# A change to a kernel

A Trainium2 kernel in Tile. Each change is traced through the code before it is run; then its result is given, and at the end why.

## The kernel

This version passes the check below.

~~~python
from contextlib import ExitStack
import concourse.bass as bass
import concourse.tile as tile
from concourse import mybir
from concourse.bass import ts
from concourse.masks import make_identity
from concourse._compat import with_exitstack
F32 = mybir.dt.float32
AF = mybir.ActivationFunctionType
ALU = mybir.AluOpType
AX = mybir.AxisListType
P = 128
EPS = 1e-5
NEG = -1e30
@with_exitstack
def kernel_body(ctx: ExitStack, tc: tile.TileContext, a: dict, out: bass.AP):
    nc = tc.nc
    x = a["x"]
    B, T, D = x.shape
    NT = B * T
    KC = D // P
    SUP = 512
    NS = NT // SUP
    Q = SUP // P
    GRP = 2048
    NG = NT // GRP
    GB = GRP // T
    SG = GRP // SUP
    H1 = a["W1T"].shape[1]
    HC = H1 // P
    NL = a["WihT"].shape[0]
    G4 = a["WihT"].shape[2]
    NM = G4 // P
    assert T == 64 and D == 256 and NT % GRP == 0
    def rows(t):
        return t.rearrange("b t d -> (b t) d").rearrange("(s q p) d -> s p q d", p=P, q=Q)
    x_r, out_r = rows(x), rows(out)
    const = ctx.enter_context(tc.tile_pool(name="const", bufs=1))
    psum = ctx.enter_context(tc.tile_pool(name="psum", bufs=8, space=bass.MemoryType.PSUM))
    dram = ctx.enter_context(tc.tile_pool(name="dram", bufs=1, space=bass.MemoryType.DRAM))
    hpool = ctx.enter_context(tc.tile_pool(name="hpool", bufs=1))
    def other_end(name, bufs):
        scope = ExitStack()
        return scope, scope.enter_context(tc.tile_pool(name=name, bufs=bufs, side="right"))
    last, hlast = other_end("hlast", 1)
    lstm_weights, lw = other_end("lw", 2)
    graph_weights, first = other_end("first", 1)
    def bank():
        return psum.tile([P, 512], F32, tag="ps", name="ps")
    def load_const(name, src, shape, pool=const):
        t = pool.tile(shape, F32, tag=name, name=name)
        nc.scalar.dma_start(t, src)
        return t
    def row_bcast(name, src, n, pool=const):
        t = pool.tile([P, n], F32, tag=name, name=name)
        nc.scalar.dma_start(t, bass.AP(tensor=src.tensor, offset=src.offset, ap=[[0, P], [1, n]]))
        return t
    def weight(name, src, pool=const):
        k, m = src.shape
        return load_const(name, src.rearrange("(c p) m -> p c m", p=P), [P, k // P, m], pool)
    ident = const.tile([P, P], F32, tag="ident", name="ident")
    make_identity(nc, ident)
    ones = const.tile([P, P], F32, tag="ones", name="ones")
    nc.gpsimd.memset(ones, 1.0)
    mhalf = const.tile([P, 8], F32, tag="mhalf", name="mhalf")
    nc.gpsimd.memset(mhalf, -0.5)
    def block_diag(name, src):
        t = const.tile([P, P], F32, tag=name, name=name)
        nc.vector.memset(t, 0.0)
        for r in range(0, P, T):
            nc.scalar.dma_start(t[r : r + T, r : r + T], src)
        return t
    adj_bd = block_diag("adj_bd", a["adj"])
    adjT_bd = block_diag("adjT_bd", a["adjT"])
    wg0 = weight("wg0", a["Wg0"], first)
    bg0 = row_bcast("bg0", a["bg0"], D, first)
    wg1 = weight("wg1", a["Wg1"], first)
    bg1 = load_const("bg1", a["bg1"], [P, KC], first)
    bih = load_const("bih", a["bih"], [P, NL, NM])
    bhh = load_const("bhh", a["bhh"], [P, NL, NM])
    w1 = weight("w1", a["W1T"])
    w2 = weight("w2", a["W2T"])
    bn1 = load_const("bn1", a["bn1"], [P, 3, HC])
    bn2 = load_const("bn2", a["bn2"], [P, 3, KC])
    wqk = const.tile([P, KC, D], F32, tag="wqk", name="wqk")
    wvo = const.tile([P, KC, D], F32, tag="wvo", name="wvo")
    lbias = const.tile([P, NL, NM], F32, tag="lbias", name="lbias")
    nc.vector.tensor_add(lbias, bih, bhh)
    rs_col = const.tile([P, 1], F32, tag="rs_col", name="rs_col")
    nc.vector.reduce_sum(rs_col, adj_bd, axis=AX.X)
    rsb = first.tile([P, D], F32, tag="rsb", name="rsb")
    nc.vector.tensor_scalar_mul(rsb, bg0, rs_col)
    rs_row = first.tile([P, P], F32, tag="rs_row", name="rs_row")
    ps = bank()
    nc.tensor.matmul(ps[:, :P], ones, adjT_bd, start=True, stop=True)
    nc.vector.tensor_copy(rs_row, ps[:, :P])
    ahT = const.tile([P, P], F32, tag="ahT", name="ahT")
    scr = first.tile([P, P], F32, tag="scr", name="scr")
    deg = const.tile([P, 4], F32, tag="deg", name="deg")
    nc.vector.tensor_add(scr, adj_bd, ident)
    nc.vector.reduce_sum(deg[:, 0:1], scr, axis=AX.X)
    nc.vector.tensor_mul(scr, scr, ident)
    nc.vector.reduce_sum(deg[:, 1:2], scr, axis=AX.X)
    nc.vector.tensor_add(ahT, adjT_bd, ident)
    nc.vector.reduce_sum(deg[:, 2:3], ahT, axis=AX.X)
    nc.vector.tensor_add(deg[:, 0:1], deg[:, 0:1], deg[:, 2:3])
    nc.vector.tensor_sub(deg[:, 0:1], deg[:, 0:1], deg[:, 1:2])
    nc.gpsimd.tensor_tensor(deg[:, 3:4], deg[:, 0:1], mhalf[:, 0:1], ALU.pow)
    dd = first.tile([P, P], F32, tag="dd", name="dd")
    nc.vector.tensor_scalar_mul(dd, ident, deg[:, 3:4])
    ps = bank()
    nc.tensor.matmul(ps[:, :P], ones, dd, start=True, stop=True)
    nc.vector.scalar_tensor_tensor(ahT, ahT, deg[:, 3:4], ps[:, :P], op0=ALU.mult, op1=ALU.mult)
    adj3 = const.tile([P, 3, P], F32, tag="adj3", name="adj3")
    nc.vector.tensor_mul(adj3[:, 0, :], adjT_bd, ident)
    nc.gpsimd.affine_select(adj3[:, 1, :], adjT_bd, pattern=[[-1, P]], base=0, channel_multiplier=1,
                            compare_op=ALU.is_gt, fill=0.0)
    nc.gpsimd.affine_select(adj3[:, 2, :], adjT_bd, pattern=[[1, P]], base=0, channel_multiplier=-1,
                            compare_op=ALU.is_gt, fill=0.0)
    smask = const.tile([P, P], F32, tag="smask", name="smask")
    nc.gpsimd.affine_select(smask, adj_bd, pattern=[[-1, P]], base=0, channel_multiplier=1,
                            compare_op=ALU.is_ge, fill=NEG)
    nc.vector.memset(smask[T:P, 0:T], NEG)
    def bcast_q(t):
        return t[:, None, :].to_broadcast([P, Q, t.shape[1]])
    def layernorm_relu(pool, src, tag="ln_h", bufs=None):
        st = pool.tile([P, Q, 6], F32, tag="ln_st", name="ln_st")
        mv = pool.tile([P, Q, 2], F32, tag="ln_mv", name="ln_mv")
        rn = pool.tile([P, 2, Q], F32, tag="ln_rn", name="ln_rn")
        h = pool.tile([P, Q, D], F32, tag=tag, name=tag, bufs=bufs)
        for q in range(Q):
            nc.vector.bn_stats(st[:, q, :], src[:, q, :])
            nc.vector.bn_aggr(mv[:, q, :], st[:, q, :])
        nc.vector.tensor_scalar_add(rn[:, 0, :], mv[:, :, 1], EPS)
        nc.gpsimd.tensor_tensor(rn[:, 0, :], rn[:, 0, :], mhalf[:, :Q], ALU.pow)
        nc.vector.scalar_tensor_tensor(rn[:, 1, :], mv[:, :, 0], -1.0, rn[:, 0, :],
                                       op0=ALU.mult, op1=ALU.mult)
        for q in range(Q):
            nc.scalar.activation(h[:, q, :], src[:, q, :], AF.Relu,
                                 bias=rn[:, 1, q : q + 1], scale=rn[:, 0, q : q + 1])
        return h
    def aggregate(pool, h, mT, tag):
        g = pool.tile([P, KC, SUP], F32, tag=tag, name=tag)
        for c in range(KC):
            p_ = bank()
            for q in range(Q):
                nc.tensor.matmul(p_[:, ts(q, P)], h[:, q, ts(c, P)], mT, start=True, stop=True)
            nc.vector.tensor_copy(g[:, c, :], p_)
        return g
    def to_token_major(src, add, dst):
        for q2 in range(0, Q, 2):
            p_ = bank().rearrange("p (q d) -> p q d", q=2)
            for q in range(2):
                for c in range(KC):
                    nc.tensor.transpose(p_[:, q, ts(c, P)], src(c, q2 + q), ident)
            nc.vector.tensor_add(dst[:, q2 : q2 + 2, :], add[:, q2 : q2 + 2, :], p_)
    hbuf = [(hpool if g < NG else hlast).tile([P, KC, GRP], F32, tag=f"hT{g}", name=f"hT{g}")
            for g in range(NG + 1)]
    hT = hbuf[1:]
    def place(s):
        return hbuf[s // SG], (s % SG) * SUP
    def graphs(s, c):
        v = hT[s // SG][:, c, :].rearrange("p (t b) -> p b t", b=GB)
        b = (s % SG) * (SUP // T)
        return v[:, b : b + SUP // T, :]
    def pipelined(gens, skew):
        gens, live, r = list(gens), [], 0
        with tc.manual_schedule():
            while gens or live:
                if gens and r % skew == 0:
                    live.insert(0, gens.pop(0))
                live = [g for g in live if next(g, "end") != "end"]
                r += 1
    with tc.tile_pool(name="pa", bufs=2) as pa, tc.tile_pool(name="pax", bufs=3) as pax:
        def graph_part(s):
            xt = pax.tile([P, Q, D], F32, tag="xt", name="xt")
            nc.sync.dma_start(xt, x_r[s])
            h = layernorm_relu(pa, xt)
            yield
            g0 = aggregate(pa, h, adjT_bd, "g0")
            yield
            h1 = pa.tile([P, Q, D], F32, tag="h1", name="h1")
            for q2 in range(0, Q, 2):
                p_ = bank().rearrange("p (q d) -> p q d", q=2)
                for q in range(2):
                    for c in range(KC):
                        nc.tensor.matmul(p_[:, q, :], g0[:, c, ts(q2 + q, P)], wg0[:, c, :],
                                         start=(c == 0), stop=(c == KC - 1))
                nc.vector.tensor_add(h1[:, q2 : q2 + 2, :], p_,
                                     rsb[:, None, :].to_broadcast([P, 2, D]))
            nc.scalar.activation(h1, h1, AF.Relu)
            yield
            g1 = aggregate(pa, h1, adjT_bd, "g1")
            yield
            for o in range(KC):
                p_ = bank()
                for c in range(KC):
                    nc.tensor.matmul(p_, wg1[:, c, ts(o, P)], g1[:, c, :],
                                     start=(c == 0), stop=(c == KC - 1))
                t = pa.tile([P, SUP], F32, tag="h2", name="h2")
                nc.vector.scalar_tensor_tensor(
                    t.rearrange("p (q n) -> p q n", q=Q), bcast_q(rs_row), bg1[:, o : o + 1],
                    p_.rearrange("p (q n) -> p q n", q=Q), op0=ALU.mult, op1=ALU.add)
                nc.scalar.activation(graphs(s, o), t.rearrange("p (b t) -> p b t", t=T), AF.Relu)
            yield
        pipelined(map(graph_part, range(NS)), 1)
    graph_weights.close()
    with tc.tile_pool(name="wt", bufs=1) as wt:
        wqkv = wt.tile([P, KC, 3 * D], F32, tag="wqkv", name="wqkv")
        nc.scalar.dma_start(wqkv, a["Wqkv"].rearrange("(c p) m -> p c m", p=P))
        wo = wt.tile([P, KC, D], F32, tag="wo", name="wo")
        nc.scalar.dma_start(wo, a["Wo"].rearrange("(c p) m -> p c m", p=P))
        wT = wt.tile([P, 3 * KC, D], F32, tag="wT", name="wT")
        for k in range(3):
            p_ = bank().rearrange("p (d c) -> p d c", d=KC)
            for d in range(KC):
                for c in range(KC):
                    nc.tensor.transpose(p_[:, d, ts(c, P)], wqkv[:, c, ts(k * KC + d, P)], ident)
            nc.vector.tensor_copy(wT[:, k * KC : (k + 1) * KC, :], p_)
        for left, right, to in ((0, wT[:, KC : 2 * KC, :], wqk), (2, wo, wvo)):
            p_ = bank().rearrange("p (c m) -> p c m", c=KC)
            for c in range(KC):
                for d in range(KC):
                    nc.tensor.matmul(p_[:, c, :], wT[:, left * KC + d, ts(c, P)], right[:, d, :],
                                     start=(d == 0), stop=(d == KC - 1))
            nc.vector.tensor_copy(to, p_)
    with tc.tile_pool(name="lg", bufs=2) as lg, \
            tc.tile_pool(name="lh", bufs=3) as lh:
        for p in range(1, NL + 1):
            l = p - 1
            wih = lw.tile([P, KC, G4], F32, tag="wih", name="wih")
            nc.sync.dma_start(wih, a["WihT"][l].rearrange("(c p) m -> p c m", p=P))
            whh = None
            if p > 1:
                whh = lw.tile([P, KC, G4], F32, tag="whh", name="whh")
                nc.sync.dma_start(whh, a["WhhT"][l].rearrange("(c p) m -> p c m", p=P))
            nw = T // p
            per = 512 // GB
            nblk = -(-nw // per)
            cut = [i * nw // nblk for i in range(nblk + 1)]
            blocks = [(g, w0, w1 - w0) for g in range(NG) for w0, w1 in zip(cut, cut[1:])]
            def cols(blk, c, j):
                g, w0, n = blk
                v = hT[g][:, c, :].rearrange("p (t b) -> p t b", b=GB)
                return v[:, w0 * p + j : (w0 + n - 1) * p + j + 1 : p, :]
            def step(blk, j, state):
                last = j == p - 1
                N = blk[2] * GB
                gate = {}
                for name, gi, fn in (("i", 0, AF.Sigmoid), ("g", 2, AF.Tanh),
                                     ("f", 1, AF.Sigmoid), ("o", 3, AF.Sigmoid)):
                    if name == "f" and j == 0:
                        continue
                    gt = lg.tile([P, KC, 512], F32, tag=f"g{name}", name=f"g{name}")
                    gate[name] = gt
                    for hc in range(KC):
                        m = gi * KC + hc
                        p_ = bank()
                        ops = [(wih, cols(blk, c, j), c) for c in range(KC)]
                        if j > 0:
                            ops += [(whh, state["h"][:, c, :N], c) for c in range(KC)]
                        for n, (w, r, c) in enumerate(ops):
                            o_ = p_[:, :N]
                            if n < KC:
                                o_ = o_.rearrange("p (w b) -> p w b", b=GB)
                            nc.tensor.matmul(o_, w[:, c, ts(m, P)], r,
                                             start=(n == 0), stop=(n == len(ops) - 1))
                        nc.scalar.activation(gt[:, hc, :N], p_[:, :N], fn,
                                             bias=lbias[:, l, m : m + 1])
                i_, g_, o_ = (gate[k][:, :, :N] for k in "igo")
                if j == 0:
                    cell = lg.tile([P, KC, 512], F32, tag="cell", name="cell")
                    state["c"] = cell
                    c_ = cell[:, :, :N]
                    nc.vector.tensor_mul(c_, i_, g_)
                else:
                    c_ = state["c"][:, :, :N]
                    nc.vector.tensor_mul(i_, i_, g_)
                    nc.vector.tensor_mul(c_, gate["f"][:, :, :N], c_)
                    nc.vector.tensor_add(c_, c_, i_)
                nc.scalar.activation(g_, c_, AF.Tanh)
                if not last:
                    hn = lh.tile([P, KC, 512], F32, tag="hn", name="hn")
                    nc.vector.tensor_mul(hn[:, :, :N], o_, g_)
                    state["h"] = hn
                else:
                    for c in range(KC):
                        nc.vector.tensor_mul(
                            cols(blk, c, j),
                            gate["o"][:, c, :N].rearrange("p (w b) -> p w b", b=GB),
                            gate["g"][:, c, :N].rearrange("p (w b) -> p w b", b=GB))
            for k in range(0, len(blocks), 2):
                pair = [(blk, {}) for blk in blocks[k : k + 2]]
                for j in range(p):
                    for blk, state in pair:
                        step(blk, j, state)
    lstm_weights.close()
    x1d = [dram.tile([P, Q, D], F32, tag=f"x1d{s}", name=f"x1d{s}") for s in range(NS)]
    def bn_coeffs(pool, stats, nch, prm, name):
        mv = pool.tile([P, nch, 2], F32, tag=f"{name}mv", name=f"{name}mv")
        co = const.tile([P, 3, nch], F32, tag=f"{name}co", name=f"{name}co")
        for c in range(nch):
            nc.vector.bn_aggr(mv[:, c, :], stats[:, c, :, :].rearrange("p s k -> p (s k)"))
        nc.vector.tensor_scalar_add(co[:, 2, :], mv[:, :, 1], EPS)
        nc.gpsimd.tensor_tensor(co[:, 2, :], co[:, 2, :], mhalf[:, :nch], ALU.pow)
        nc.vector.tensor_mul(co[:, 0, :], co[:, 2, :], prm[:, 1, :])
        nc.vector.tensor_mul(co[:, 1, :], mv[:, :, 0], co[:, 0, :])
        nc.vector.tensor_sub(co[:, 1, :], prm[:, 2, :], co[:, 1, :])
        return co
    with tc.tile_pool(name="pz", bufs=1) as pz:
        zb = [pz.tile([P, HC - KC, SUP], F32, tag=f"z{s}", name=f"z{s}") for s in range(NS)]
        st1 = pz.tile([P, HC, NS, 6], F32, tag="st1", name="st1")
        st2 = pz.tile([P, KC, NS, 6], F32, tag="st2", name="st2")
        def zslot(s, c):
            g, c0 = place(s)
            return g[:, c, c0 : c0 + SUP] if c < KC else zb[s][:, c - KC, :]
        def first_product(s, pb, pbx):
            xt = pbx.tile([P, Q, D], F32, tag="xt", name="xt")
            nc.sync.dma_start(xt, x_r[s])
            hs = pb.tile([P, KC, SUP], F32, tag="hs", name="hs")
            for c in range(KC):
                nc.gpsimd.tensor_copy(hs[:, c, :].rearrange("p (b t) -> p b t", t=T), graphs(s, c))
            x1 = pbx.tile([P, Q, D], F32, tag="x1", name="x1")
            yield
            to_token_major(lambda c, q: hs[:, c, ts(q, P)], xt, x1)
            nc.sync.dma_start(x1d[s], x1)
            h = layernorm_relu(pb, x1)
            yield
            ag = aggregate(pb, h, ahT, "ag")
            yield
            for o in range(HC):
                p_ = bank()
                for c in range(KC):
                    nc.tensor.matmul(p_, w1[:, c, ts(o, P)], ag[:, c, :],
                                     start=(c == 0), stop=(c == KC - 1))
                z = zslot(s, o)
                nc.scalar.activation(z, p_, AF.Identity, bias=bn1[:, 0, o : o + 1])
                nc.vector.bn_stats(st1[:, o, s, :], z)
            yield
        with tc.tile_pool(name="pb", bufs=2) as pb, tc.tile_pool(name="pbx", bufs=2) as pbx:
            pipelined((first_product(s, pb, pbx) for s in range(NS)), 1)
        last.close()
        late = ctx.enter_context(tc.tile_pool(name="late", bufs=1, side="right"))
        wl2 = [weight(f"wl2_{k}", a["W"][k], late) for k in range(3)]
        bl2 = row_bcast("bl2", a["bias"], D, late)
        co1 = bn_coeffs(pz, st1, HC, bn1, "bn1")
        def second_product(s):
            for c in range(HC):
                z = zslot(s, c)
                nc.scalar.activation(z, z, AF.Relu, bias=co1[:, 1, c : c + 1],
                                     scale=co1[:, 0, c : c + 1])
            yield
            acc = []
            for o in range(KC):
                p_ = bank()
                acc.append(p_)
                for c in range(HC):
                    nc.tensor.matmul(p_, w2[:, c, ts(o, P)], zslot(s, c),
                                     start=(c == 0), stop=(c == HC - 1))
            for o in range(KC):
                y = zslot(s, o)
                nc.vector.tensor_scalar_add(y, acc[o], bn2[:, 0, o : o + 1])
                nc.vector.bn_stats(st2[:, o, s, :], y)
            yield
        pipelined(map(second_product, range(NS)), 1)
        co2 = bn_coeffs(pz, st2, KC, bn2, "bn2")
    with tc.tile_pool(name="pc", bufs=2) as pc, tc.tile_pool(name="pc1", bufs=1) as pc1:
        def rest(s):
            g, c0 = place(s)
            x1 = pc.tile([P, Q, D], F32, tag="x1", name="x1")
            nc.sync.dma_start(x1, x1d[s])
            y = g[:, :, c0 : c0 + SUP]
            for c in range(KC):
                nc.vector.tensor_scalar(y[:, c, :], y[:, c, :], co2[:, 0, c : c + 1],
                                        co2[:, 1, c : c + 1], op0=ALU.mult, op1=ALU.add)
            yield
            x2 = pc.tile([P, Q, D], F32, tag="x2", name="x2")
            to_token_major(lambda c, q: y[:, c, ts(q, P)], x1, x2)
            h = layernorm_relu(pc, x2)
            nc.gpsimd.tensor_add(x2, x2, bcast_q(bl2))
            yield
            ag = pc1.tile([P, KC, 3, SUP], F32, tag="ag3", name="ag3")
            for c in range(KC):
                for q2 in range(0, Q, 2):
                    half = [bank()[:, : 6 * T].rearrange("p (q k n) -> p q k n", q=2, k=3)
                            for _ in range(2)]
                    for q in range(2):
                        for b in range(2):
                            r = slice(b * T, (b + 1) * T)
                            nc.tensor.matmul(half[b][:, q], h[r, q2 + q, ts(c, P)], adj3[r, :, r],
                                             start=True, stop=True)
                    for b in range(2):
                        copy = nc.vector.tensor_copy if b else nc.scalar.copy
                        to = ag[:, c, :, q2 * P : (q2 + 2) * P].rearrange("p k (q n) -> p q k n", q=2)
                        copy(to[:, :, :, b * T : (b + 1) * T], half[b])
            yield
            x3 = pc.tile([P, Q, D], F32, tag="x3", name="x3", bufs=4)
            for q2 in range(0, Q, 2):
                p_ = bank().rearrange("p (q d) -> p q d", q=2)
                for q in range(2):
                    for n in range(3 * KC):
                        c, k = divmod(n, 3)
                        nc.tensor.matmul(p_[:, q, :], ag[:, c, k, ts(q2 + q, P)], wl2[k][:, c, :],
                                         start=(n == 0), stop=(n == 3 * KC - 1))
                nc.vector.tensor_add(x3[:, q2 : q2 + 2, :], x2[:, q2 : q2 + 2, :], p_)
            h = layernorm_relu(pc, x3, "ln_h3", 4)
            yield
            h3T = pc.tile([P, KC, SUP], F32, tag="h3T", name="h3T")
            for c in range(KC):
                p_ = bank()
                for q in range(Q):
                    nc.tensor.transpose(p_[:, ts(q, P)], h[:, q, ts(c, P)], ident)
                nc.vector.tensor_copy(h3T[:, c, :], p_)
            yield
            qk = pc1.tile([P, KC, SUP], F32, tag="qk", name="qk")
            for o in range(KC):
                p_ = bank()
                for c in range(KC):
                    nc.tensor.matmul(p_, wqk[:, c, ts(o, P)], h3T[:, c, :],
                                     start=(c == 0), stop=(c == KC - 1))
                nc.scalar.copy(qk[:, o, :], p_)
            yield
            p_ = bank()
            for q in range(Q):
                for c in range(KC):
                    nc.tensor.matmul(p_[:, ts(q, P)], qk[:, c, ts(q, P)], h3T[:, c, ts(q, P)],
                                     start=(c == 0), stop=(c == KC - 1))
            sc = pc1.tile([P, Q, P], F32, tag="sc", name="sc")
            nc.vector.scalar_tensor_tensor(sc, p_.rearrange("p (q n) -> p q n", q=Q), D ** -0.5,
                                           bcast_q(smask), op0=ALU.mult, op1=ALU.add)
            mx = pc.tile([P, 3, Q], F32, tag="mx", name="mx", bufs=3)
            nc.vector.tensor_reduce(mx[:, 0, :], sc, AX.X, ALU.max, negate=True)
            for q in range(Q):
                nc.scalar.activation(sc[:, q, :], sc[:, q, :], AF.Exp, bias=mx[:, 0, q : q + 1],
                                     accum_out=mx[:, 1, q : q + 1])
            nc.vector.reciprocal(mx[:, 2, :], mx[:, 1, :])
            yield
            p_ = bank()
            for q in range(Q):
                nc.tensor.transpose(p_[:, ts(q, P)], sc[:, q, :], ident)
            eT = pc1.tile([P, SUP], F32, tag="eT", name="eT")
            nc.vector.tensor_copy(eT, p_)
            yield
            yT = pc1.tile([P, KC, SUP], F32, tag="yT", name="yT")
            for c in range(KC):
                p_ = bank()
                for q in range(Q):
                    nc.tensor.matmul(p_[:, ts(q, P)], h[:, q, ts(c, P)], eT[:, ts(q, P)],
                                     start=True, stop=True)
                nc.scalar.copy(yT[:, c, :], p_)
            yield
            for q2 in range(0, Q, 2):
                p_ = bank().rearrange("p (q d) -> p q d", q=2)
                for q in range(2):
                    for c in range(KC):
                        nc.tensor.matmul(p_[:, q, :], yT[:, c, ts(q2 + q, P)], wvo[:, c, :],
                                         start=(c == 0), stop=(c == KC - 1))
                for q in range(2):
                    nc.vector.scalar_tensor_tensor(x3[:, q2 + q, :], p_[:, q, :],
                                                   mx[:, 2, q2 + q : q2 + q + 1],
                                                   x3[:, q2 + q, :], op0=ALU.mult, op1=ALU.add)
            nc.sync.dma_start(out_r[s], x3)
            yield
        pipelined(map(rest, range(NS)), 2)
def kernel(x, adj, L0_gnn_Wg0, L0_gnn_bg0, L0_gnn_Wg1, L0_gnn_bg1, L0_gnn_Wih, L0_gnn_Whh,
           L0_gnn_bih, L0_gnn_bhh, L1_gnn_W1, L1_gnn_b1, L1_gnn_g1, L1_gnn_be1, L1_gnn_W2,
           L1_gnn_b2, L1_gnn_g2, L1_gnn_be2, L2_gnn_W, L2_gnn_bias, L3_gnn_Wqkv, L3_gnn_Wo):
    import numpy as np
    import concourse.bacc as bacc
    from concourse.bass_utils import run_bass_kernel_spmd as run
    def cols(v):
        v = np.asarray(v)
        v = v.reshape(*v.shape[:-1], -1, P)
        return np.moveaxis(v, -1, 0)
    laid = {
        "x": x, "adj": adj, "adjT": np.asarray(adj).T,
        "Wg0": L0_gnn_Wg0, "bg0": L0_gnn_bg0, "Wg1": L0_gnn_Wg1, "bg1": cols(L0_gnn_bg1),
        "WihT": np.asarray(L0_gnn_Wih).transpose(0, 2, 1),
        "WhhT": np.asarray(L0_gnn_Whh).transpose(0, 2, 1),
        "bih": cols(L0_gnn_bih), "bhh": cols(L0_gnn_bhh),
        "W1T": np.asarray(L1_gnn_W1).T, "W2T": np.asarray(L1_gnn_W2).T,
        "bn1": cols(np.stack([L1_gnn_b1, L1_gnn_g1, L1_gnn_be1])),
        "bn2": cols(np.stack([L1_gnn_b2, L1_gnn_g2, L1_gnn_be2])),
        "W": L2_gnn_W, "bias": L2_gnn_bias, "Wqkv": L3_gnn_Wqkv, "Wo": L3_gnn_Wo,
    }
    nc = bacc.Bacc("TRN2", target_bir_lowering=False, num_devices=1)
    arrays, aps = {}, {}
    for name, v in laid.items():
        v = np.ascontiguousarray(v)
        arrays[f"in_{name}_dram"] = v
        aps[name] = nc.dram_tensor(f"in_{name}_dram", v.shape, mybir.dt.from_np(v.dtype),
                                   kind="ExternalInput").ap()
    out = nc.dram_tensor("out_dram", x.shape, F32, kind="ExternalOutput").ap()
    with tile.TileContext(nc) as tc:
        kernel_body(tc, aps, out)
    r = run(nc, [arrays], core_ids=[0])
    return r.results[0]["out_dram"]
~~~

## The check

Each version is built for the chip and then run in the instruction-level simulator with its race detector on. The run must end, and the outputs must be finite and agree with the reference within bounds. A version can fail by a data race, a semaphore race, a deadlock, NaN or inf, wrong values, a read of memory that it has not written, or a refusal by the build. The simulator fills memory that was never written with NaN and refuses most reads of bytes that still belong to an earlier tile. Tile gives a tile its slot at its first write; tiles of one tag take their slots in the order in which the code first writes them, while other ready work may be reordered; a deadlock over slots is found when the kernel is built. The race detector takes semaphore waits and drains, with what follows from them, as order. Queue order serves between TensorE's matmuls and transposes, except in the row-tile case below; on another engine it does not order a compute instruction's write after an earlier compute instruction's read, whatever the distance. It also counts as data races, when nothing orders them, two engines on one PSUM bank and 32-partition quadrant, reads included; two matmuls from different row tiles of one tiling mode into one bank and quadrant; and two Pool instructions in which different Q7 cores both read or both write the same 16 partitions, the cores being counted from each operand's start partition. A wait on an engine's compute instruction covers its earlier compute instructions. Most reads of SBUF or PSUM bytes last written under another tensor's name are refused, padding included.

## Change 1, to the kernel above

~~~diff
--- before.py
+++ after.py
@@ -60,12 +60,12 @@
         return load_const(name, src.rearrange("(c p) m -> p c m", p=P), [P, k // P, m], pool)
     ident = const.tile([P, P], F32, tag="ident", name="ident")
     make_identity(nc, ident)
-    ones = const.tile([P, P], F32, tag="ones", name="ones")
+    ones = first.tile([P, P], F32, tag="ones", name="ones")
     nc.gpsimd.memset(ones, 1.0)
     mhalf = const.tile([P, 8], F32, tag="mhalf", name="mhalf")
     nc.gpsimd.memset(mhalf, -0.5)
     def block_diag(name, src):
-        t = const.tile([P, P], F32, tag=name, name=name)
+        t = first.tile([P, P], F32, tag=name, name=name)
         nc.vector.memset(t, 0.0)
         for r in range(0, P, T):
             nc.scalar.dma_start(t[r : r + T, r : r + T], src)
@@ -78,12 +78,8 @@
     bg1 = load_const("bg1", a["bg1"], [P, KC], first)
     bih = load_const("bih", a["bih"], [P, NL, NM])
     bhh = load_const("bhh", a["bhh"], [P, NL, NM])
-    w1 = weight("w1", a["W1T"])
-    w2 = weight("w2", a["W2T"])
     bn1 = load_const("bn1", a["bn1"], [P, 3, HC])
     bn2 = load_const("bn2", a["bn2"], [P, 3, KC])
-    wqk = const.tile([P, KC, D], F32, tag="wqk", name="wqk")
-    wvo = const.tile([P, KC, D], F32, tag="wvo", name="wvo")
     lbias = const.tile([P, NL, NM], F32, tag="lbias", name="lbias")
     nc.vector.tensor_add(lbias, bih, bhh)
     rs_col = const.tile([P, 1], F32, tag="rs_col", name="rs_col")
@@ -154,9 +150,8 @@
                 for c in range(KC):
                     nc.tensor.transpose(p_[:, q, ts(c, P)], src(c, q2 + q), ident)
             nc.vector.tensor_add(dst[:, q2 : q2 + 2, :], add[:, q2 : q2 + 2, :], p_)
-    hbuf = [(hpool if g < NG else hlast).tile([P, KC, GRP], F32, tag=f"hT{g}", name=f"hT{g}")
-            for g in range(NG + 1)]
-    hT = hbuf[1:]
+    hT = [(hpool if g < NG - 1 else hlast).tile([P, KC, GRP], F32, tag=f"hT{g}", name=f"hT{g}")
+          for g in range(NG)]
     def place(s):
         return hbuf[s // SG], (s % SG) * SUP
     def graphs(s, c):
@@ -171,11 +166,32 @@
                     live.insert(0, gens.pop(0))
                 live = [g for g in live if next(g, "end") != "end"]
                 r += 1
+    A11, A12, A21, A22, S1, S2, S4 = range(7)
+    S3 = A21
+    OF = (None, A11, A12, S4, A22, S1, S2, S3)
+    def load_lstm(src, tag):
+        w = lw.tile([P, 7, 4, P], F32, tag=tag, name=tag, bufs=2 if tag == "wih" else 1)
+        v = src.rearrange("(c p) (g h m) -> h c p g m", p=P, g=4, m=P)
+        for h in range(2):
+            for c in range(2):
+                nc.sync.dma_start(w[:, 2 * h + c], v[h, c])
+        return w
+    def weight_sums(w):
+        g = nc.gpsimd
+        g.tensor_add(w[:, S1], w[:, A21], w[:, A22])
+        g.tensor_sub(w[:, S2], w[:, S1], w[:, A11])
+        g.tensor_sub(w[:, S3], w[:, A11], w[:, A21])
+        g.tensor_sub(w[:, S4], w[:, A12], w[:, S2])
+    GATES = (("i", 0, AF.Sigmoid), ("g", 2, AF.Tanh), ("f", 1, AF.Sigmoid), ("o", 3, AF.Sigmoid))
     with tc.tile_pool(name="pa", bufs=2) as pa, tc.tile_pool(name="pax", bufs=3) as pax:
         def graph_part(s):
             xt = pax.tile([P, Q, D], F32, tag="xt", name="xt")
+            if s == 5:
+                wih0.append(load_lstm(a["WihT"][0], "wih"))
             nc.sync.dma_start(xt, x_r[s])
             h = layernorm_relu(pa, xt)
+            if s == 9:
+                weight_sums(wih0[0])
             yield
             g0 = aggregate(pa, h, adjT_bd, "g0")
             yield
@@ -203,97 +219,175 @@
                     p_.rearrange("p (q n) -> p q n", q=Q), op0=ALU.mult, op1=ALU.add)
                 nc.scalar.activation(graphs(s, o), t.rearrange("p (b t) -> p b t", t=T), AF.Relu)
             yield
+        wih0 = []
         pipelined(map(graph_part, range(NS)), 1)
     graph_weights.close()
-    with tc.tile_pool(name="wt", bufs=1) as wt:
-        wqkv = wt.tile([P, KC, 3 * D], F32, tag="wqkv", name="wqkv")
-        nc.scalar.dma_start(wqkv, a["Wqkv"].rearrange("(c p) m -> p c m", p=P))
-        wo = wt.tile([P, KC, D], F32, tag="wo", name="wo")
-        nc.scalar.dma_start(wo, a["Wo"].rearrange("(c p) m -> p c m", p=P))
-        wT = wt.tile([P, 3 * KC, D], F32, tag="wT", name="wT")
-        for k in range(3):
-            p_ = bank().rearrange("p (d c) -> p d c", d=KC)
-            for d in range(KC):
-                for c in range(KC):
-                    nc.tensor.transpose(p_[:, d, ts(c, P)], wqkv[:, c, ts(k * KC + d, P)], ident)
-            nc.vector.tensor_copy(wT[:, k * KC : (k + 1) * KC, :], p_)
-        for left, right, to in ((0, wT[:, KC : 2 * KC, :], wqk), (2, wo, wvo)):
-            p_ = bank().rearrange("p (c m) -> p c m", c=KC)
-            for c in range(KC):
-                for d in range(KC):
-                    nc.tensor.matmul(p_[:, c, :], wT[:, left * KC + d, ts(c, P)], right[:, d, :],
-                                     start=(d == 0), stop=(d == KC - 1))
-            nc.vector.tensor_copy(to, p_)
-    with tc.tile_pool(name="lg", bufs=2) as lg, \
-            tc.tile_pool(name="lh", bufs=3) as lh:
-        for p in range(1, NL + 1):
-            l = p - 1
-            wih = lw.tile([P, KC, G4], F32, tag="wih", name="wih")
-            nc.sync.dma_start(wih, a["WihT"][l].rearrange("(c p) m -> p c m", p=P))
-            whh = None
-            if p > 1:
-                whh = lw.tile([P, KC, G4], F32, tag="whh", name="whh")
-                nc.sync.dma_start(whh, a["WhhT"][l].rearrange("(c p) m -> p c m", p=P))
+    with tc.tile_pool(name="lg", bufs=1) as lg, tc.tile_pool(name="lh", bufs=2) as lh:
+        events = []
+        def at(t, fn, *args):
+            events.append((t, len(events), fn, args))
+        def wide(v):
+            return v.rearrange("p (w b) -> p w b", b=GB)
+        def cols(blk, c, p, j):
+            g, w0, n = blk
+            v = hT[g][:, c, :].rearrange("p (t b) -> p t b", b=GB)
+            return v[:, w0 * p + j : (w0 + n - 1) * p + j + 1 : p, :]
+        def pairs_of(p):
             nw = T // p
             per = 512 // GB
             nblk = -(-nw // per)
             cut = [i * nw // nblk for i in range(nblk + 1)]
-            blocks = [(g, w0, w1 - w0) for g in range(NG) for w0, w1 in zip(cut, cut[1:])]
-            def cols(blk, c, j):
-                g, w0, n = blk
-                v = hT[g][:, c, :].rearrange("p (t b) -> p t b", b=GB)
-                return v[:, w0 * p + j : (w0 + n - 1) * p + j + 1 : p, :]
-            def step(blk, j, state):
-                last = j == p - 1
-                N = blk[2] * GB
-                gate = {}
-                for name, gi, fn in (("i", 0, AF.Sigmoid), ("g", 2, AF.Tanh),
-                                     ("f", 1, AF.Sigmoid), ("o", 3, AF.Sigmoid)):
-                    if name == "f" and j == 0:
-                        continue
-                    gt = lg.tile([P, KC, 512], F32, tag=f"g{name}", name=f"g{name}")
-                    gate[name] = gt
-                    for hc in range(KC):
-                        m = gi * KC + hc
-                        p_ = bank()
-                        ops = [(wih, cols(blk, c, j), c) for c in range(KC)]
-                        if j > 0:
-                            ops += [(whh, state["h"][:, c, :N], c) for c in range(KC)]
-                        for n, (w, r, c) in enumerate(ops):
-                            o_ = p_[:, :N]
-                            if n < KC:
-                                o_ = o_.rearrange("p (w b) -> p w b", b=GB)
-                            nc.tensor.matmul(o_, w[:, c, ts(m, P)], r,
-                                             start=(n == 0), stop=(n == len(ops) - 1))
-                        nc.scalar.activation(gt[:, hc, :N], p_[:, :N], fn,
-                                             bias=lbias[:, l, m : m + 1])
-                i_, g_, o_ = (gate[k][:, :, :N] for k in "igo")
-                if j == 0:
-                    cell = lg.tile([P, KC, 512], F32, tag="cell", name="cell")
-                    state["c"] = cell
-                    c_ = cell[:, :, :N]
-                    nc.vector.tensor_mul(c_, i_, g_)
-                else:
-                    c_ = state["c"][:, :, :N]
-                    nc.vector.tensor_mul(i_, i_, g_)
-                    nc.vector.tensor_mul(c_, gate["f"][:, :, :N], c_)
-                    nc.vector.tensor_add(c_, c_, i_)
-                nc.scalar.activation(g_, c_, AF.Tanh)
-                if not last:
-                    hn = lh.tile([P, KC, 512], F32, tag="hn", name="hn")
-                    nc.vector.tensor_mul(hn[:, :, :N], o_, g_)
-                    state["h"] = hn
-                else:
-                    for c in range(KC):
-                        nc.vector.tensor_mul(
-                            cols(blk, c, j),
-                            gate["o"][:, c, :N].rearrange("p (w b) -> p w b", b=GB),
-                            gate["g"][:, c, :N].rearrange("p (w b) -> p w b", b=GB))
-            for k in range(0, len(blocks), 2):
-                pair = [(blk, {}) for blk in blocks[k : k + 2]]
+            parts = [(w0, w1 - w0) for w0, w1 in zip(cut, cut[1:])]
+            if nblk % 2 == 0 and nw % nblk == 0:
+                return [[(g, *w) for w in parts[k : k + 2]] for g in range(NG)
+                        for k in range(0, nblk, 2)]
+            return [[(g + d, *w) for d in range(2)] for g in range(0, NG, 2) for w in parts]
+        def input_sums(st, j):
+            t = st["tx"] = lh.tile([P, 4, 512], F32, tag="tx", name="tx")
+            b = [[cols(blk, c, st["p"], j) for c in range(KC)] for blk in st["blk"]]
+            t1, t2, t3, t4 = (wide(t[:, k, : st["N"]]) for k in range(4))
+            yield nc.vector.tensor_sub(t1, b[1][0], b[0][0])
+            yield nc.vector.tensor_sub(t2, b[1][1], t1)
+            yield nc.vector.tensor_sub(t3, b[1][1], b[1][0])
+            yield nc.vector.tensor_sub(t4, b[0][1], t2)
+        def state(st, n, h_of_o, last, j):
+            o, tanh_c = h_of_o
+            if last:
+                for c in range(KC):
+                    nc.vector.tensor_mul(cols(st["blk"][n], c, st["p"], j),
+                                         wide(o[:, n, c, : st["N"]]), wide(tanh_c[:, n, c, : st["N"]]))
+                return
+            if n == 0:
+                st["h"] = lh.tile([P, 2, KC, 512], F32, tag="h", name="h")
+            nc.vector.tensor_mul(st["h"][:, n, :, : st["N"]], o[:, n, :, : st["N"]],
+                                 tanh_c[:, n, :, : st["N"]])
+        def state_sums(st):
+            N = st["N"]
+            t = st["th"] = lh.tile([P, 3, 512], F32, tag="th", name="th")
+            h = st["h"][:, :, :, :N]
+            yield nc.vector.tensor_sub(t[:, 0, :N], h[:, 1, 0], h[:, 0, 0])
+            yield nc.vector.tensor_sub(t[:, 1, :N], h[:, 1, 1], t[:, 0, :N])
+            yield nc.vector.tensor_sub(h[:, 1, 0], h[:, 1, 1], h[:, 1, 0])
+            yield nc.vector.tensor_sub(t[:, 2, :N], h[:, 0, 1], t[:, 1, :N])
+        def gate(t0, d, st, j, l, w, gi, fn):
+            N = st["N"]
+            blk, r = st["blk"], {}
+            wih, whh = w
+            def product(bank_, k):
+                if bank_ not in r:
+                    r[bank_] = bank()
+                first_ = (bank_, k) in (("a", 1), ("b", 5), ("c", 2))
+                p_, tx = r[bank_], st["tx"]
+                x_ = (cols(blk[0], 0, st["p"], j), cols(blk[0], 1, st["p"], j),
+                      cols(blk[1], 1, st["p"], j), *(wide(tx[:, i, :N]) for i in (3, 0, 1, 2)))[k - 1]
+                nc.tensor.matmul(wide(p_[:, :N]), wih[0][:, OF[k], gi, :], x_,
+                                 start=first_, stop=(j == 0), skip_group_check=True)
+                if j:
+                    h, th = st["h"], st["th"]
+                    h_ = (h[:, 0, 0, :N], h[:, 0, 1, :N], h[:, 1, 1, :N], th[:, 2, :N], th[:, 0, :N],
+                          th[:, 1, :N], h[:, 1, 0, :N])[k - 1]
+                    nc.tensor.matmul(p_[:, :N], whh[0][:, OF[k], gi, :], h_,
+                                     start=False, stop=True, skip_group_check=True)
+            def slot(n, hc):
+                return r["G"][:, n, hc, :N]
+            def new():
+                r["G"] = lg.tile([P, 2, KC, 512], F32, tag="gate", name="gate", bufs=4)
+            def act(n, hc, bank_=None):
+                m = gi * KC + hc
+                to = r["G"][:, :, hc, :N] if n is None else slot(n, hc)
+                nc.scalar.activation(to, r[bank_][:, :N] if bank_ else to, fn,
+                                     bias=lbias[:, l, m : m + 1])
+            def add(n, hc, bank_):
+                nc.vector.tensor_add(slot(n, hc), slot(n, hc), r[bank_][:, :N])
+            def copy(op, n, hc, bank_):
+                op(slot(n, hc), r[bank_][:, :N])
+            at(t0 - 0.01, new)
+            for k, (bank_, pr) in {0: ("c", 2), 1: ("a", 1), 3: ("b", 5), 4: ("a", 6), 9: ("a", 7),
+                                   12: ("a", 4), 13: ("b", 3)}.items():
+                at(t0 + k * d, product, bank_, pr)
+            at(t0 + 1 * d, copy, nc.scalar.copy, 0, 0, "c")
+            at(t0 + 2 * d, add, 0, 0, "a")
+            at(t0 + 4 * d, copy, nc.vector.tensor_copy, 1, 1, "b")
+            at(t0 + 5 * d, copy, nc.scalar.copy, 1, 0, "a")
+            at(t0 + 10 * d, add, 1, 1, "a")
+            at(t0 + 10 * d + 0.8, act, 1, 1)
+            at(t0 + 13 * d, act, 0, 1, "a")
+            at(t0 + 14 * d, add, 1, 0, "b")
+            at(t0 + 14 * d + 0.8, act, None, 0)
+            return r, t0 + 14 * d + 2.0
+        def both(fn, st, *tiles):
+            def one(n):
+                fn(*((t["G"] if isinstance(t, dict) and "G" in t else st["c"])[:, n, :, : st["N"]]
+                     for t in tiles))
+            return one
+        def tanh_of(o_, c):
+            nc.scalar.activation(o_, c, AF.Tanh)
+        def step(t0, st, j, last, l, w):
+            p = st["p"]
+            d = max(st["N"] / 512 * 0.86, 0.2) * (2 if j else 1)
+            sums = input_sums(st, j)
+            for k in range(4):
+                at(t0 - 5 + k, next, sums)
+            g, end, t = {}, {}, t0
+            for name, gi, fn in GATES:
+                if j or name != "f":
+                    g[name], end[name] = gate(t, d, st, j, l, w, gi, fn)
+                    t += 7 * d
+            if j == 0:
+                def new_cell():
+                    st["c"] = lh.tile([P, 2, KC, 512], F32, tag="cell", name="cell")
+                at(end["g"] - 0.01, new_cell)
+                e = end["g"]
+                for n, engine in enumerate((nc.gpsimd, nc.vector)):
+                    at(e, both(engine.tensor_mul, st, "c", g["i"], g["g"]), n)
+                squash, g["t"] = both(tanh_of, st, g["g"], "c"), g["g"]
+                ready = (e + 4.0, e + 5.5)
+            else:
+                mul = both(nc.gpsimd.tensor_mul, st, g["g"], g["i"], g["g"])
+                keep = both(nc.gpsimd.tensor_mul, st, "c", g["f"], "c")
+                plus = both(nc.gpsimd.tensor_add, st, "c", "c", g["g"])
+                e = end["f"]
+                for n in range(2):
+                    at(end["g"] + 0.1 * n, mul, n)
+                    at(e + 0.2 * n, keep, n)
+                    at(e + 0.2 * n + 0.1, plus, n)
+                squash, g["t"] = both(tanh_of, st, g["f"], "c"), g["f"]
+                ready = (e + 6.0, e + 11.0)
+            for n in range(2):
+                at(ready[n], squash, n)
+                h_at = max(ready[n] + 1.5, end["o"] + 1.5 * n)
+                at(h_at, lambda n=n: state(st, n, (g["o"]["G"], g["t"]["G"]), last, j))
+            if not last:
+                sums = state_sums(st)
+                for k in range(4):
+                    at(h_at + 1.5 + k, next, sums)
+            return t
+        wt = {l: ([], []) for l in range(NL)}
+        def load(l, which):
+            src, tag = (a["WihT"], "wih") if which == 0 else (a["WhhT"], "whh")
+            wt[l][which].append(load_lstm(src[l], tag))
+        t = 0.0
+        wt[0][0].append(wih0[0])
+        for p in range(1, NL + 1):
+            l = p - 1
+            if p < NL:
+                at(t, load, l + 1, 0)
+                at(t + 40, lambda l=l: weight_sums(wt[l + 1][0][0]))
+            if p > 1:
+                at(t + (12.1 if p > 2 else 0), load, l, 1)
+            whh_due = p > 1
+            pairs = pairs_of(p)
+            for k in range(0, len(pairs), 2):
+                sts = [{"blk": blk, "N": blk[0][2] * GB, "p": p} for blk in pairs[k : k + 2]]
                 for j in range(p):
-                    for blk, state in pair:
-                        step(blk, j, state)
+                    for st in sts:
+                        if j and whh_due:
+                            whh_due = False
+                            at(t - 6, lambda l=l: weight_sums(wt[l][1][0]))
+                        t = step(t, st, j, j == p - 1, l, wt[l])
+        with tc.manual_schedule():
+            for _, _, fn, args in sorted(events, key=lambda e: e[:2]):
+                fn(*args)
     lstm_weights.close()
     x1d = [dram.tile([P, Q, D], F32, tag=f"x1d{s}", name=f"x1d{s}") for s in range(NS)]
     def bn_coeffs(pool, stats, nch, prm, name):
@@ -307,7 +401,11 @@
         nc.vector.tensor_mul(co[:, 1, :], mv[:, :, 0], co[:, 0, :])
         nc.vector.tensor_sub(co[:, 1, :], prm[:, 2, :], co[:, 1, :])
         return co
+    spare = ctx.enter_context(tc.tile_pool(name="spare", bufs=1))
+    hbuf = [spare.tile([P, KC, GRP], F32, tag="hS", name="hS"), *hT]
     with tc.tile_pool(name="pz", bufs=1) as pz:
+        w1 = weight("w1", a["W1T"], pz)
+        w2 = weight("w2", a["W2T"], pz)
         zb = [pz.tile([P, HC - KC, SUP], F32, tag=f"z{s}", name=f"z{s}") for s in range(NS)]
         st1 = pz.tile([P, HC, NS, 6], F32, tag="st1", name="st1")
         st2 = pz.tile([P, KC, NS, 6], F32, tag="st2", name="st2")
@@ -343,6 +441,12 @@
         late = ctx.enter_context(tc.tile_pool(name="late", bufs=1, side="right"))
         wl2 = [weight(f"wl2_{k}", a["W"][k], late) for k in range(3)]
         bl2 = row_bcast("bl2", a["bias"], D, late)
+        wqk = late.tile([P, KC, D], F32, tag="wqk", name="wqk")
+        wvo = late.tile([P, KC, D], F32, tag="wvo", name="wvo")
+        products = ExitStack()
+        wt = products.enter_context(tc.tile_pool(name="wt", bufs=1))
+        wqkv = weight("wqkv", a["Wqkv"], wt)
+        wo = weight("wo", a["Wo"], wt)
         co1 = bn_coeffs(pz, st1, HC, bn1, "bn1")
         def second_product(s):
             for c in range(HC):
@@ -364,6 +468,22 @@
             yield
         pipelined(map(second_product, range(NS)), 1)
         co2 = bn_coeffs(pz, st2, KC, bn2, "bn2")
+        with tc.manual_schedule():
+            wT = wt.tile([P, 3 * KC, D], F32, tag="wT", name="wT")
+            for k in range(3):
+                p_ = bank().rearrange("p (d c) -> p d c", d=KC)
+                for d in range(KC):
+                    for c in range(KC):
+                        nc.tensor.transpose(p_[:, d, ts(c, P)], wqkv[:, c, ts(k * KC + d, P)], ident)
+                nc.scalar.copy(wT[:, k * KC : (k + 1) * KC, :], p_)
+            for left, right, to in ((0, wT[:, KC : 2 * KC, :], wqk), (2, wo, wvo)):
+                p_ = bank().rearrange("p (c m) -> p c m", c=KC)
+                for c in range(KC):
+                    for d in range(KC):
+                        nc.tensor.matmul(p_[:, c, :], wT[:, left * KC + d, ts(c, P)],
+                                         right[:, d, :], start=(d == 0), stop=(d == KC - 1))
+                nc.scalar.copy(to, p_)
+        products.close()
     with tc.tile_pool(name="pc", bufs=2) as pc, tc.tile_pool(name="pc1", bufs=1) as pc1:
         def rest(s):
             g, c0 = place(s)
~~~

### Trace

1. The diff, hunk by hunk.
 - `ones`, `adj_bd` and `adjT_bd` move from `const` to `first`.
 - `w1` and `w2` move to `pz`; `wqk` and `wvo` move to `late`.
 - `hbuf` becomes `hT` (NG tiles), with `hS` in `spare` added later.
 - `load_lstm` and `weight_sums` add seven-block weight tiles. Tag `wih` has 2 slots and `whh` has 1. Layer 0 is loaded inside `graph_part`.
 - The LSTM becomes an event list sorted by time under `tc.manual_schedule()`. Its tags are `gate` (4 slots) and `tx`, `h`, `th`, `cell` (2 each), with PSUM banks "a", "b", "c" per gate.
 - The attention weight products move after `second_product`, in pool `wt`.

2. Do the moved masks outlive `first`? `adjT_bd` is read by `rs_row`, `ahT`, `adj3` and `aggregate(pa, h, adjT_bd, ...)`, all before `graph_weights.close()`. `ones` and `adj_bd` are also read only before it. Closed.

3. Is `place` sound? `hbuf = [hS, *hT]`, so `place(s)` uses the buffer one before `graphs(s, c)`, as earlier. After `last.close()` the highest index is NG-1, which is `hT[NG - 2]` in `hpool`. Closed. `hbuf` is bound before the first call of `place`.

4. Space. B is not printed. With NG = 4, the LSTM phase holds hpool 49152, hlast 16384, lw 3 × 14336 = 43008, lg 4 × 8192 = 32768, and lh 2 × (8192 + 8192 + 6144 + 8192) = 61440. That is 202752 bytes plus roughly 3.7 KB of `const`, against about 208 KiB. It fits for that size. Later phases drop `lw`, `lg` and `lh`.

5. Seven-product algebra. S1 = A21+A22, S2 = S1-A11, S3 = A11-A21 (written over A21 after S1 has read it), S4 = A12-S2. The input side gives b10-b00, b11-t1, b11-b10 and b01-t2. Output (0,0) is product 2 plus product 1; the others follow the Winograd chain. `first_` starts each bank once and later products accumulate with `start=False`. A read between them is allowed on the chip: the Trainium skill's PSUM page permits a synchronised read of a partial sum, and the products here all pass `skip_group_check=True`. Closed.

6. PSUM. A gate holds "c" for d, "a" for 1d to 13d and "b" for 3d to 14d. Gates start 7d apart, so two overlap. At most six banks are wanted, of 8. Closed.

7. Slots of `gate` within p = 1. T = 64 and GB = 32, so N = 512 and d = 0.86. A step makes i, g, o at 0, 7d, 14d, each first written by `at(t0 + 1 * d, copy, nc.scalar.copy, 0, 0, "c")`. The next step starts at 21d; call that time 0.
 - Old i ends at 2.0 (the mul at `end["g"]`).
 - Old g and o end at max(9.0, 7d + 3.5) = 9.52.
 - The new first writes come at 0.86, 6.88 and 12.9.
 - At 0.86 the fourth slot is free, at 6.88 old i is gone, and at 12.9 old g and o are gone.
 Closed for p = 1.

8. p = 2, j = 1 followed by j = 1. d = 1.72 and the step lasts 28d. With time 0 at its end:
 - old i ended at -9.94;
 - old g ends at 2.2 (`plus`);
 - old f and o end at the last `state`. `e = end["f"]` = 2.0, `ready[1]` = 13.0, `end["o"]` = 14.04, so `h_at` for n = 1 is 15.54.
 The new i, g, f first writes are at 1.72, 13.76 and 25.8. Enough slots. Closed.

9. p = 2, j = 1 followed by j = 0. Does this occur? nw = 32 and nblk = 2, so `pairs_of(2)` gives one pair per group. With NG = 4 that is four pairs handled two at a time: after the first two finish j = 1, the third begins j = 0. Here d falls back to 0.86. With time 0 at that boundary:
 - new i is first written at 0.86 and takes the free slot (old i);
 - new g is first written at 6.88 and takes old g, freed at about 2.2;
 - new o is first written at 15 × 0.86 = 12.9.
 Live at 12.9 are old f and old o (until 15.54), new i (until its mul at 21d + 2 = 20.06) and new g. That is four tiles in four slots, and new o is the fifth.

10. Can the wait for that slot clear? The waiting instruction is a ScalarE copy at 12.9.
 - Old f and o are released by `state` for n = 1. It reads the result of `at(ready[n], squash, n)` for n = 1, which is `nc.scalar.activation(..., AF.Tanh)` at 13.0, behind the copy on the same engine.
 - New i is released by the multiplies at 20.06. They need new g complete, whose last activation is `at(t0 + 14 * d + 0.8, act, None, 0)` at 6.02 + 12.04 + 0.8 = 18.86, also ScalarE and also behind the copy.
 - New g is held longer still, since it also takes the tanh.
 The Trainium skill's TensorE page calls the ScalarE queue strict FIFO. Every release lies behind the instruction that waits for it, so the order contains a cycle.

11. Could other work be reordered to escape it? The events are sorted and emitted inside `tc.manual_schedule()`, whose name and use imply the written order. Its implementation is not printed, and this is the one assumption.

12. The same count at the p = 2 to p = 3 boundary. `12.1 if p > 2` suggests NL is at least 3. Then N = 320 and d = 0.5375, so new o is first written at 8.06. Old f and o last until 15.54 and the old tanh for n = 1 is at 13.0. Again four are live, so the fault repeats more widely.

13. Layer boundaries in `hT`. If NL is 4, the last p = 3 write (n = 1, group 3) comes at +14.5. The second p = 4 step takes `input_sums` over group 3 from 18.06 - 5 = 13.06, so it would read position 32 and others before their update. That would give wrong values, but NL is not printed and the slot cycle is met first.

14. `whh` has one slot. For p = 3 its load is at +12.1, while the last p = 2 product with the old tile is at t - 7d + 13d = +10.32. Closed. The first `tx` write of step n+2 at 42d - 5 = 31.1 follows the last use at 26d = 22.4. Closed.

15. Tail. `wt`, `wqkv` and `wo` are loaded before the moved products, `products.close()` precedes the close of `pz`, and `nc.scalar.copy` from PSUM to SBUF is legal. Closed.

16. Weighing. The slot cycle of steps 9 and 10 depends only on printed offsets, NG = 4 and emitted order, and is found when the kernel is built. The stale read of step 13 is conditional and later. The forecast is a deadlock over the four `gate` slots at the first j = 1 to j = 0 transition of p = 2.

Verdict before the run: it deadlocks (chance of passing: 27 in 100).

### Result

The version deadlocked.

~~~text
DeadlockException: Deadlock detected!
Tile wih_2760 (needed by I-2761, InstDMACopy from kernel.py::177) is waiting for a slot of tag 'wih' (without tag= or offset=, a tile's tag is its name) of pool 'lw' (bufs=2); all of that tag's slots are held by wih_1351, wih_1934.
Tile gate_2398 (needed by I-2407, InstTensorCopy from kernel.py::303) is waiting for a slot of tag 'gate' (without tag= or offset=, a tile's tag is its name) of pool 'lg' (bufs=4); all of that tag's slots are held by gate_2291, gate_2318, gate_2352, gate_2374.
If the tiles on a line above must be live at the same time, raise bufs= for their tag or give some of them another tag.
  line 614, in kernel: with tile.TileContext(nc) as tc:
~~~

## Trying a fix

Steps 9 and 10 found it: `gate_2398` is the third block pair's `o`; `gate_2291`, `gate_2318`, `gate_2352` and `gate_2374` are old `f`, old `o`, new `i` and new `g`. `wih_2760`'s wait follows from it. The `wih` index implies NL at least 4, so step 13 needs mending too.

~~~diff
--- before.py
+++ after.py
@@ -342,5 +342,5 @@
                     at(e, both(engine.tensor_mul, st, "c", g["i"], g["g"]), n)
                 squash, g["t"] = both(tanh_of, st, g["g"], "c"), g["g"]
-                ready = (e + 4.0, e + 5.5)
+                ready = (e + 3.0, e + 4.5)
             else:
                 mul = both(nc.gpsimd.tensor_mul, st, g["g"], g["i"], g["g"])
@@ -386,4 +386,6 @@
                             at(t - 6, lambda l=l: weight_sums(wt[l][1][0]))
                         t = step(t, st, j, j == p - 1, l, wt[l])
+                if p > 1:
+                    t += 10.0
         with tc.manual_schedule():
             for _, _, fn, args in sorted(events, key=lambda e: e[:2]):
~~~

With the gap, new `o` comes at 22.9 in p = 2 and 18.06 entering p = 3, past the 15.54 release. Layer 4's early read moves from 13.06 to 23.06, past the write at 14.5. The earlier `ready` puts p = 3's j = 0 release at 8.0, before 8.87. No space is added, since a fifth slot would exceed the budget of about 208 KiB. Later phases, which the build never finished scheduling, remain the risk. Chance of passing: 73 in 100.

The patched version passed the check.

The run confirms that the patched version builds and passes; it was not run on a chip. The patch cures the fault. It gives up most of the overlap across each transition from a last step to a j = 0 step after p = 1. A gap of 2.64 would already put the release ahead of new `o` within p = 2; entering p = 3 that takes 7.48. The `ready` hunk was not tested alone and is not proven necessary: that order held no cycle.

## Why change 1 failed

The deciding rule comes from the code and the message: where the engine's order is fixed, as under `tc.manual_schedule()` here, a slot wait cannot clear when every release of a slot of that tag is, or depends on, an instruction queued behind the waiting one on its engine. Before the change, `gi`, `gg`, `gf` and `go` each had two slots of their own, and each step was written whole, with its tanh and state ahead of that block's next gates, so no hand-set time put a release behind its waiter.

On a chip. The build stops while the instructions are being ordered, so no program exists and nothing reaches a chip.

The trace in hindsight. The forecast was right, and steps 9 and 10 decided it with the true cause. Step 8 is false in one number: "old g ends at 2.2". `plus` for n = 1 is at `e + 0.2 * n + 0.1`, which is 2.3; step 9 repeats "about 2.2". Steps 6 and 14 count at one pace only. At the boundary of step 9, old o, new i and new g overlap from 6.02, so three gates overlap and not two, still within six banks. At the start of p = 3 in the failing version, the first `tx` write of step n+2 is at 21 × 0.5375 - 5 = 6.29, before the last use of the old tile at 8.6; the message does not report that tag, and the patched version moves that write to 16.29. Step 11 rested on the unprinted `tc.manual_schedule()`, and steps 4, 9 and 16 on an unprinted NG = 4; the message fits both. The early read of step 13 was never run by itself.

To carry over. When a hand-timed event order changes its pace from step to step, count the live tiles of each tag where a slow step meets a fast one. Then check whether every release is, or depends on, an instruction emitted behind the one that waits for the slot, on that one's engine.
